# A change to a kernel

A Trainium2 kernel in raw Bass. Each change is traced through the code before it is run; then its result is given, and at the end why.

## The inputs

The reference program's inputs, by name, type and shape:

~~~text
x: float32 [4, 512, 512]
ctx_512: float32 [4, 512, 128]
L0_attn_Wq: float32 [512, 512]
L0_attn_Wk: float32 [512, 512]
L0_attn_Wv: float32 [512, 512]
L0_attn_Wo: float32 [512, 512]
L0_attn_gate: float32 [1, 16, 1, 1]
L0_xattn_Wq: float32 [128, 128]
L0_xattn_Wk: float32 [128, 128]
L0_xattn_gamma_raw: float32 []
L0_ffn_w_cls: float32 [64, 512]
L0_ffn_bias: float32 [64]
L0_ffn_w_gate_up: float32 [32, 512, 512]
L0_ffn_w_down: float32 [32, 256, 512]
L1_attn_w_q: float32 [512, 512]
L1_attn_w_k: float32 [512, 512]
L1_attn_w_v: float32 [512, 512]
L1_attn_w_o: float32 [512, 512]
L1_xattn_Wq: float32 [512, 512]
L1_xattn_Wkv_expand: float32 [1024, 128]
L1_xattn_Wout: float32 [512, 512]
L1_ffn_W1: float32 [2048, 512]
L1_ffn_W2: float32 [512, 2048]
L1_ffn_W3: float32 [2048, 512]
~~~

## The kernel

This version passes the check below. Parts that the changes do not touch are left out, as marked.

~~~python
from contextlib import ExitStack, contextmanager
from dataclasses import dataclass
import concourse.bass as bass
from concourse import mybir
ALU = mybir.AluOpType
ACT = mybir.ActivationFunctionType
AX = mybir.AxisListType
F32 = mybir.dt.float32
F32R = mybir.dt.float32r
BF16 = mybir.dt.bfloat16
I32 = mybir.dt.int32
U32 = mybir.dt.uint32
P = 128
B, S, D = 4, 512, 512
T = B * S
NT = S // P
NC = D // P
H, HD = 16, 32
HID = 2048
HC = P // HD
# ... lines 21 to 48 left out
def constants(nc, env):
    with semaphores(nc) as take, ExitStack() as ctx:
        done = take("const_done")
        copied = take("const_copied")
        block = ctx.enter_context(nc.Block())
        ident = env.ident
        @block.gpsimd
        def _(pool):
            pool.memset(ident[:], 0.0).then_inc(done, 1)
            pool.memset(env.minus_half[:], -0.5).then_inc(done, 1)
            pool.memset(env.blockmask[:], 1.0).then_inc(done, 1)
            pool.wait_ge(done, 3)
            mask = env.blockmask[:].rearrange("p (h w) -> p h w", w=HD + 1)
            pool.affine_select(out=mask, in_=mask, compare_op=ALU.is_ge, fill=0.0, base=0,
                               pattern=[[-HD, HC], [0, HD + 1]], channel_multiplier=1).then_inc(done, 1)
            pool.wait_ge(done, 4)
            pool.affine_select(out=mask, in_=mask, compare_op=ALU.is_ge, fill=0.0, base=HD - 1,
                               pattern=[[HD, HC], [0, HD + 1]], channel_multiplier=-1).then_inc(done, 1)
            pool.affine_select(out=ident[:], in_=ident[:], compare_op=ALU.not_equal, fill=1.0, base=0,
                               pattern=[[-1, P]], channel_multiplier=1).then_inc(done, 1)
        @block.vector
        def _(dve):
            dve.wait_ge(done, 6)
            dve.tensor_copy(env.ident_r[:], ident[:]).then_inc(copied, 1)
            dve.wait_ge(copied, 1)
def causal_masks(nc, qk, kq):
    with semaphores(nc) as take, ExitStack() as ctx:
# ... lines 76 to 87 left out
        def _(dve):
            dve.wait_ge(made, 3)
            dve.tensor_copy(qk[:], raw[:, 0, :]).then_inc(copied, 1)
            dve.tensor_copy(kq[:], raw[:, 1, :]).then_inc(copied, 1)
            dve.wait_ge(copied, 2)
def load_weights(nc, env, tag, jobs, also=None, sp_end=None, pool_aside=None, dve_aside=None):
    stages = [(n, r) for n, (w, _, _) in enumerate(jobs) for r in range(w.shape[0] // 512)]
    with semaphores(nc) as take, ExitStack() as ctx:
        sem = lambda n: take(f"{tag}_{n}")
# ... lines 97 to 105 left out
        def _(sp):
            for s, (n, r) in enumerate(stages):
                w = jobs[n][0]
                if s >= 2:
                    sp.wait_ge(turned, sum(1 for q, _ in banks if q <= s - 2))
# ... lines 111 to 139 left out
        def _(dve):
            for u, (s, c) in enumerate(banks):
# ... lines 142 to 146 left out
                else:
                    dve.wait_ge(high_done, sum(1 for q, _ in banks[:u + 1] if jobs[stages[q][0]][2] is not None))
# ... lines 149 to 152 left out
class Signal:
    def __init__(self, nc, sem, per, start=None):
        self.sem, self.per, self.start = sem, per, per if start is None else start
        if self.start:
            nc.sync.sem_inc(sem, self.start)
    def wait(self, eng, b, n):
        assert self.start + n > 0
        eng.wait_ge(self.sem, b * self.per + n + self.start)
def batches(eng, body):
    with eng.Fori(0, B - 1) as b:
        body(b, True)
    body(B - 1, False)
def attention_pairs(nc, env, tag, x_in, x_out, wq, wk, wv, wo, ctx_in=None, causal=False, routed=None):
    KC = NC if ctx_in is None else 1
    G = B * NC
    QUAD, PAIRS, STACKS, KROWS = HC, 2 * NT, 3, 3 * HD
    with semaphores(nc) as take, ExitStack() as ctx:
        def sb(name, shape, dtype=F32):
            return ctx.enter_context(nc.sbuf_tensor(f"{tag}_{name}", shape, dtype))
        def sem(name):
            return take(f"{tag}_{name}")
# ... lines 174 to 181 stand in the diff
        qk = sb("qk", [P, STACKS, 2, QUAD, S], F32R)
# ... lines 183 to 207 stand in the diff
                pool.indirect_dma_start(landing(b, j, k), None, routed.out_rows,
# ... lines 209 to 237 stand in the diff
            causal_masks(nc, causal_qk, causal_kq)
        xnT, oT = pair("xnT", [P, NC, S]), sb("oT", [P, NC, S])
        part = sb("part", [P, 4, S], F32R)
        v = sb("v", [P, 2, NT, D])
        probs = sb("probs", [P, 2, QUAD, S])
        res = sb("res", [P, 2, D])
# ... lines 244 to 250 stand in the diff
        NUM, SUMS = 6, 7
        turn = {}
# ... lines 253 to 258 left out
        def unit(g, s):
            kind, u = UNITS.get((g % NC, s), (None, 0))
            b = g // NC - 1 if kind == "o" else g // NC + 1
# ... lines 262 to 271 stand in the diff
                    place("kq", g, s)
                if has(g + 1):
                    place("qk", g + 1, s)
# ... lines 275 to 286 left out
        def banks(key, lo=0, hi=512):
            n = turn[key] % 3
            return ps[:, 2 * n:2 * n + 2, lo:hi]
        def bank(key, i, lo=0, hi=512, rows=P):
            return ps[0:rows, 2 * (turn[key] % 3) + i, lo:hi]
# ... lines 292 to 298 stand in the diff
        values_done, sums_done, values_out, sums_out = (sem(n) for n in ("values_done", "sums_done", "values_out", "sums_out"))
        rec_done, o_done, y_ready = (sem(n) for n in ("rec_done", "o_done", "y_ready"))
# ... lines 301 to 303 left out
        def wait_drained(eng, *key):
            eng.wait_ge(free(key), turn[key] // 3 + 1)
# ... lines 306 to 311 left out
        def _(sp):
            def stack(g):
                wait_drained(sp, "p", g)
                if g >= STACKS:
                    sp.wait_ge(kq_ready, PAIRS * (g - STACKS + 1))
                i = g % STACKS
                for r, pick in enumerate((slice(1, 3), slice(1, 4, 2), slice(0, 3, 2))):
                    for j in range(QUAD):
                        sp.dma_start(qk[r * HD:(r + 1) * HD, i, :, j, :].bitcast(F32),
                                     part[j * HD:(j + 1) * HD, pick, :].bitcast(F32)).then_inc(stack_in[i], 16)
            def load_residual(b, u):
                if 2 * b + u >= 1:
                    sp.wait_ge(res_out, 16 * (2 * b + u))
                sp.dma_start(res[:], x_pairs[b, u]).then_inc(res_in, 16)
# ... lines 326 to 348 stand in the diff
        @block.tensor
        def _(pe):
# ... lines 351 to 354 left out
            def scores_qk(g, s):
                t, w = s // 2, s % 2
                if s == 0:
                    pe.wait_ge(stack_in[g % STACKS], 16 * 3 * QUAD * (g // STACKS + 1))
                key, n = claim("qk", g, s), width(t)
                for i in range(2):
                    j = 2 * w + i
                    mm = pe.matmul(bank(key, i, 0, n), qk[0:KROWS, g % STACKS, 0, j, t * P:(t + 1) * P], qk[0:KROWS, g % STACKS, 1, j, 0:n],
# ... lines 363 to 366 left out
            def turn_maxima(g):
                wait_drained(pe, "qk", g, PAIRS - 1)
                key = claim("mx", g)
                pe.transpose(bank(key, 0, 0, P, NT * QUAD), negmax[:, g % 2, :], env.ident[:]).then_inc(mx_ready, 1)
# ... lines 371 to 401 left out
            def half(g, n):
# ... lines 403 to 406 left out
            def project(g):
# ... lines 408 to 412 left out
                for i, (w, src, n) in enumerate(((wqT, xnT, NC), (wkT, xnT if ctx_in is None else cT, KC))):
                    for dc in range(n):
                        mm = split_mm(pe, bank(key, i), [p[:, dc, c * P:(c + 1) * P] for p in w], [p[:, dc, :] for p in src], dc == 0, dc == n - 1)
                    mm.then_inc(p_ready, 1)
            def turn_x(b):
                for u in range(2):
                    key = claim("xT", b, u)
                    for i in range(2):
                        c = 2 * u + i
# ... lines 422 to 428 stand in the diff
                pe.wait_ge(ctx_loaded, 16 * (b + 1))
                for t in range(NT):
                    mm = pe.transpose(bank(key, 0, t * P, (t + 1) * P), ctx_sb[:, t, :], env.ident[:])
                mm.then_inc(cT_ready, 1)
            def values(b, u):
                key = claim("v", b, u)
                for i in range(2):
                    t = 2 * u + i
                    for dc in range(KC):
                        mm = split_mm(pe, bank(key, i), [p[:, dc, t * P:(t + 1) * P] for p in (xnT if ctx_in is None else cT)],
                                      [p[:, dc, :] for p in wvT], dc == 0, dc == KC - 1)
                mm.then_inc(v_ready, 1)
            def outputs(b, u):
                pe.wait_ge(o_done, NC * (b + 1))
                key = claim("o", b, u)
                for i in range(2):
                    t = 2 * u + i
                    for dc in range(NC):
                        mm = pe.matmul(bank(key, i), oT[:, dc, t * P:(t + 1) * P], woT[:, dc, :], start=dc == 0, stop=dc == NC - 1,
                                       skip_group_check=True)
# ... lines 449 to 455 stand in the diff
                    if has(g + 1):
                        scores_qk(g + 1, s)
                    if s >= 2 and has(g):
                        half(g, s - 2)
                    if s < 2 and has(g - 1):
                        half(g - 1, PAIRS - 2 + s)
# ... lines 462 to 475 left out
        def _(act):
# ... lines 477 to 489 left out
            for g in STEPS:
                for s in range(PAIRS):
# ... lines 492 to 505 left out
                    if kind == "x":
                        if ctx_in is not None:
                            act.wait_ge(cT_ready, b + 1)
                            act.copy(cT[0][:, 0, :], bank(("cT", b), 0)).then_inc(cT_hi, 1)
                        for i in range(2):
                            act.wait_ge(xT_ready, 2 * b + i + 1)
# ... lines 512 to 514 left out
                if has(g + 3):
                    if g + 3 >= 1:
                        act.wait_ge(stack_in[(g + 2) % STACKS], 16 * 3 * QUAD * ((g + 2) // STACKS + 1))
                    for i in range(2):
                        act.wait_ge(p_ready, 2 * (g + 3) + i + 1)
                        act.copy(part[:, 1 + i, :], bank(("p", g + 3), i)).then_inc(p_hi, 1)
        @block.vector
# ... lines 522 to 533 stand in the diff
                    dve.bn_aggr(mv[:, t, :], stats[:, t, :]).then_inc(stat, 1)
                dve.wait_ge(stat, 3 * NT * b + 2 * NT)
                for t in range(NT):
                    dve.tensor_scalar(mv[:, t, 1:2], mv[:, t, 1:2], EPS, None, ALU.add).then_inc(stat, 1)
# ... lines 538 to 546 stand in the diff
                dve.wait_ge(qk_ready, PAIRS * g + s + 1)
                if s == 0 and g >= 2:
                    dve.wait_ge(mx_ready, g - 1)
                dve.reduce_max(negmax[:, g % 2, :].rearrange("p (j t) -> p j t", t=NT)[:, 2 * w:2 * w + 2, t], banks(("qk", g, s), 0, width(t)), AX.X, negate=True).then_inc(free(("qk", g, s)), 1)
            def maxima_rows(g):
# ... lines 552 to 554 left out
                raw = bank(("mx", g), 0, 0, P, NT * QUAD)
# ... lines 556 to 558 left out
            def reciprocals(g, t):
                dve.wait_ge(sums_out, g + 1)
                dve.reciprocal(weighed[:, 1, t * P:(t + 1) * P], weighed[:, 1, t * P:(t + 1) * P]).then_inc(rec_done, 1)
# ... lines 562 to 575 stand in the diff
                    kind, b, u = unit(g, s)
                    if kind == "o":
                        dve.wait_ge(y_ready, 2 * b + u + 1)
                        dve.wait_ge(res_in, 16 * (2 * b + u + 1))
                        dve.tensor_tensor(res[:], banks(("o", b, u)), res[:], ALU.add).then_inc(free(("o", b, u)), 1)
                    if kind == "x":
                        if ctx_in is not None:
                            dve.wait_ge(cT_hi, b + 1)
                            dve.tensor_tensor(cT[1][:, 0, :], bank(("cT", b), 0), cT[0][:, 0, :].bitcast(F32), ALU.subtract).then_inc(free(("cT", b)), 1)
                        for i in range(2):
                            dve.wait_ge(xT_hi, 2 * b + i + 1)
                            dve.tensor_tensor(xnT[1][:, 2 * i:2 * i + 2, :], banks(("xT", b, i)), xnT[0][:, 2 * i:2 * i + 2, :].bitcast(F32),
                                              ALU.subtract).then_inc(free(("xT", b, i)), 1)
                if has(g + 1):
# ... lines 590 to 600 stand in the diff
                        statistics(b + 1)
                    else:
                        layernorm(b + 1)
                if c == 3 and b + 2 < B and routed is None:
                    statistics(b + 2)
        @block.gpsimd
        def _(pool):
            def rstds(b):
                pool.wait_ge(stat, 3 * NT * (b + 1))
                pool.tensor_tensor(rstd[:], mv[:, :, 1], env.minus_half[:, 0:NT], ALU.pow).then_inc(rstd_done, 1)
            def mask_diagonal(g, s):
                t, w = s // 2, s % 2
                wait_drained(pool, "kq", g, s)
                diagonal = probs[:, t % 2, 2 * w:2 * w + 2, t * P:(t + 1) * P]
# ... lines 615 to 623 stand in the diff
                if has(g - 1):
                    pool.wait_ge(rec_done, NT * g)
# ... lines 626 to 632 stand in the diff
                if routed is not None and g % NC == 0 and 1 <= g // NC + 1 < B:
                    rstds(g // NC + 1)
def attention_linear(nc, env, tag, x_in, x_out, wq, wk, wv, wo, gate):
    G = B * NC
    QUAD, PAIRS, STACKS, KROWS, LINS = HC, 2 * NT, 3, 3 * HD, 3
    CHUNKS = (0, 2, 1, 3)
    with semaphores(nc) as take, ExitStack() as ctx:
        def sb(name, shape, dtype=F32):
            return ctx.enter_context(nc.sbuf_tensor(f"{tag}_{name}", shape, dtype))
        def sem(name):
            return take(f"{tag}_{name}")
# ... lines 644 to 647 left out
        xs_in = sem("xs_in")
        x_tiles = x_in.rearrange("(b t p) d -> b p t d", p=P, t=NT)
        x_rows, out_rows = (ap.rearrange("(b t p) d -> b t p d", p=P, t=NT) for ap in (x_in, x_out))
        def xs(b):
            return v[:, b % 2]
        def load(sp, b):
            sp.dma_start(xs(b), x_tiles[b]).then_inc(xs_in, 16)
# ... lines 655 to 657 left out
        qk = sb("qk", [P, STACKS, 2, QUAD, S], F32R)
# ... lines 659 to 668 left out
        stats, mv, rstd, carrier = sb("stats", [P, NT, 6]), sb("mv", [P, NT, 2]), sb("rstd", [P, NT]), sb("carrier", [P, 1])
# ... lines 670 to 735 left out
        def bank(key, i, lo=0, hi=512, rows=P):
            return ps[0:rows, 2 * (turn[key] % 3) + i, lo:hi]
        drained = [sem(f"drained{i}") for i in range(3)]
        stack_in, mx_in = [sem(f"stack_in{i}") for i in range(STACKS)], sem("mx_in")
        res_in, res_out, const_in = sem("res_in"), sem("res_out"), sem("const_in")
        setup, gates, stat, rstd_done, xn_done = sem("setup"), sem("gates"), sem("stat"), sem("rstd_done"), sem("xn_done")
        xT_ready, xT_hi, p_ready, v_ready = sem("xT_ready"), sem("xT_hi"), sem("p_ready"), sem("v_ready")
# ... lines 743 to 751 left out
        def wait_drained(eng, *key):
            eng.wait_ge(free(key), turn[key] // 3 + 1)
# ... lines 754 to 796 left out
        def _(pe):
# ... lines 798 to 825 left out
            def weigh(g, t):
                at = chunk(g) * P
# ... lines 828 to 843 left out
            def half(g, n):
# ... lines 845 to 854 left out
            def memory(m):
                at = chunk(m) * P
# ... lines 857 to 870 left out
            def project(g):
                at = chunk(g) * P
# ... lines 873 to 1024 left out
        def _(dve):
# ... lines 1026 to 1073 left out
            def memory_out(m):
# ... lines 1075 to 1077 left out
                dve.tensor_tensor(heads(spare(m)[:, 1, 0:P]), heads(bank(("m", m), 1, 0, P)), mask, ALU.mult).then_inc(mem_done, 1)
                dve.tensor_tensor(heads(spare(m)[:, 1, P:2 * P]), bank(("m", m), 1, P, P + HD).rearrange("p (o w) -> p o w", o=1).to_broadcast([P, HC, HD]), mask,
                                  ALU.mult).then_inc(free(("m", m)), 1)
            def add_residual(b, t):
                dve.wait_ge(y_ready, NT * b + t + 1)
                dve.wait_ge(res_in, 16 * (NT * b + t + 1))
                dve.tensor_tensor(res[:], bank(("o", b, t), 0), res[:], ALU.add).then_inc(free(("o", b, t)), 1)
# ... lines 1085 to 1087 left out
            dve.memset(ones[:], 1.0).then_inc(setup, 1)
            dve.memset(qk[KROWS:KROWS + 2, :, 1].bitcast(F32), 1.0).then_inc(setup, 1)
# ... lines 1090 to 1092 left out
            for j in range(HC):
                quarter = slice(j * HD, (j + 1) * HD)
                dve.reciprocal(g_sig[quarter, :], gate_e[quarter, :].rearrange("p (c j) -> p j c", j=HC)[:, j, :]).then_inc(gates, 1)
            dve.wait_ge(gates, 2 + HC)
# ... lines 1097 to 1147 left out
        def _(pool):
            def rstds(b):
                pool.wait_ge(stat, 3 * NT * (b + 1))
                pool.tensor_tensor(rstd[:], mv[:, :, 1], env.minus_half[:, 0:NT], ALU.pow).then_inc(rstd_done, 1)
# ... lines 1152 to 1185 left out
                    rstds(b + 1)
def alloc_consts(nc, env, ctx):
# ... lines 1188 to 1194 stand in the diff
SLOTS = E_ROUTED * CAP
W_SCALE, W_EPS = 1.5, 1e-20
# ... lines 1197 to 1199 left out
def graph_and_router(nc, env, tag, x_in, x_out, ctx_in, wq, wk, gamma, w_cls, bias, slot_rows, none_row, slots, weights):
    with semaphores(nc) as take, ExitStack() as ctx:
        def sb(name, shape, dtype=F32):
            return ctx.enter_context(nc.sbuf_tensor(f"{tag}_{name}", shape, dtype))
        def sem(name):
            return take(f"{tag}_{name}")
        COUNTED = (2, 2, 2, 2)
        MOST = max(COUNTED)
        EXPONENT, MANTISSA = 8, 23
        TESTS = 1 + EXPONENT + MANTISSA
# ... lines 1210 to 1220 left out
        total, sign, offset, test, half, base = (sb(n, [P, 2, MOST]) for n in ("total", "sign", "offset", "test", "half", "base"))
        steps, powers = sb("steps", [P, 2, MOST, MANTISSA]), sb("powers", [P, MANTISSA])
        reached, spare, bound = sb("reached", [P, MOST]), sb("spare", [P, 3, MOST]), sb("bound", [P, MOST])
        work, top = sb("work", [P, 2, S]), sb("top", [P, NT, 8])
        xs, xo, xn = sb("xs", [P, NT, D]), sb("xo", [P, NT, D]), sb("xn", [P, 2, NT, D])
        stats, mv, rstd = (sb(n, [P, 2, NT, w]) for n, w in (("stats", 6), ("mv", 2), ("rstd", 1)))
        blend = sb("blend", [P, 3, NT])
        carrier, pool_carrier = sb("carrier", [P, 256]), sb("pool_carrier", [P, B])
# ... lines 1229 to 1232 left out
        before, ones = sb("before", [P, P], BF16), sb("ones", [P, P], BF16)
# ... lines 1234 to 1253 left out
        in_sem, zeroed, xs_in, stored = sem("in"), sem("zeroed"), sem("xs_in"), sem("stored")
        ctx_loaded = [sem(f"ctx_loaded{i}") for i in range(2)]
# ... lines 1256 to 1261 left out
        stat, rstd_done, blending, blended = ([sem(f"{n}{k}") for k in range(2)] for n in ("stat", "rstd_done", "blending", "blended"))
        added, added_T, xn_done = sem("added"), sem("added_T"), sem("xn_done")
# ... lines 1264 to 1277 left out
        def _(sp):
            x_tiles, out_tiles, ctx_tiles = (ap.rearrange("(b t p) d -> b p t d", p=P, t=NT) for ap in (x_in, x_out, ctx_in))
            sp.dma_start(w_raw[:, 0, :], wq).then_inc(in_sem, 16)
            sp.dma_start(w_raw[:, 1, :], wk).then_inc(in_sem, 16)
            sp.dma_start(cin[:, 0], ctx_tiles[0]).then_inc(ctx_loaded[0], 16)
# ... lines 1283 to 1285 left out
            sp.dma_start(cin[:, 1], ctx_tiles[1]).then_inc(ctx_loaded[1], 16)
            sp.dma_start(xs[:], x_tiles[0]).then_inc(xs_in, 16)
# ... lines 1288 to 1291 left out
            sp.dma_start(none_row, zeros[0:1, 0:D]).then_inc(zeroed, 16)
            for b in range(B):
                if b + 2 < B:
                    sp.wait_ge(turned, 3 * b + 1)
                    sp.dma_start(cin[:, b % 2], ctx_tiles[b + 2]).then_inc(ctx_loaded[b % 2], 16)
                if b + 1 < B:
                    sp.wait_ge(blended[0], NT * (b + 1))
                    sp.dma_start(xs[:], x_tiles[b + 1]).then_inc(xs_in, 16)
# ... lines 1300 to 1304 left out
        def _(pe):
            def queries_keys(b):
                pe.wait_ge(ctx_loaded[b % 2], 16 * (b // 2 + 1))
# ... lines 1308 to 1448 left out
        def _(dve):
# ... lines 1450 to 1484 left out
            def statistics(b, k, src):
                for t in range(NT):
                    dve.bn_stats(stats[:, k, t, :], src[:, t, :]).then_inc(stat[k], 1)
                at = (2 * NT + 1) * b
# ... lines 1489 to 1511 left out
            def exact_bounds(b):
                n, i = COUNTED[b], b % 2
                at, done = sum(COUNTED[:b]), 5 * b
# ... lines 1515 to 1565 left out
            def router(b, during_exp, at_end):
# ... lines 1567 to 1625 left out
                at = b * NT * TOPK
# ... lines 1627 to 1636 left out
        def _(pool):
# ... lines 1638 to 1642 left out
            def update(b, r, j):
# ... lines 1644 to 1660 left out
                else:
                    k, last = r - EXPONENT - 1, r == TESTS - 1
# ... lines 1663 to 1682 left out
            for k in range(MANTISSA):
                last = pool.memset(powers[:, k:k + 1], 2.0 ** -(k + 1))
# ... lines 1685 to 1707 left out
def experts(nc, env, tag, slot_rows, out_rows, w_gate_up, w_down, w2, w2_mixed):
# ... lines 1709 to 1711 left out
    PAIRS = E_ROUTED // 2
    with semaphores(nc) as take, ExitStack() as ctx:
        def sb(name, shape, dtype=F32):
            return ctx.enter_context(nc.sbuf_tensor(f"{tag}_{name}", shape, dtype))
# ... lines 1716 to 1725 left out
        STAGES = (HID // P).bit_length() - 1
# ... lines 1727 to 1750 left out
        def _(sp):
            def load(i, u):
                e = i * 2 + u
                turned[u].wait(sp, i, 0)
                sp.dma_start(rows[:, u], rows_dram[bass.ds(e, 1)].rearrange("e p t d -> (e p) t d")).then_inc(rows_in[u].sem, 16)
                gu_lo_done[u].wait(sp, i, 0)
                d_lo_done[u].wait(sp, i, 0)
                sp.dma_start(raw_gu[:, u], gu_dram[bass.ds(e, 1)].rearrange("e p c f -> (e p) c f")).then_inc(w_in[u].sem, 16)
                sp.dma_start(raw_d[:, u], d_dram[bass.ds(e, 1)].rearrange("e p c f -> (e p) c f")).then_inc(w_in[u].sem, 16)
# ... lines 1760 to 1792 left out
        def _(pe):
            def turn(i, u, after):
# ... lines 1795 to 1797 left out
                for c in range(NC):
                    for t in range(CT):
                        at = c * CAP + t * P
                        mm = pe.transpose(ps[:, at // 512, at % 512:at % 512 + P], rows[:, u, t, c * P:(c + 1) * P], env.ident[:])
                mm.then_inc(turned[u].sem, 1)
            def gate_up(i, u):
# ... lines 1804 to 1807 left out
                for f in range(F):
                    at = f * CAP
# ... lines 1810 to 1872 left out
        def _(dve):
# ... lines 1874 to 1892 left out
            def butterfly(n):
                row, stage, half = n // (2 * STAGES), n // 2 % STAGES, n % 2
# ... lines 1895 to 1920 left out
def network(nc, env, tag, x_in, x_mid, x_out, w1, w3, w2_mixed):
    HC2 = HID // P
    HALF = HC2 // 2
    with semaphores(nc) as take_outer, ExitStack() as ctx:
        def sb(name, shape, dtype=F32):
            return ctx.enter_context(nc.sbuf_tensor(f"{tag}_{name}", shape, dtype))
        w2_in = take_outer(f"{tag}_w2_in")
        xs = sb("xs", [P, NT, D])
# ... lines 1929 to 1931 left out
        xs_in = [Signal(nc, take_outer(f"{tag}_xs_in{half}"), 16) for half in range(2)]
# ... lines 1933 to 1940 left out
        for half in range(2):
# ... lines 1942 to 1944 left out
            with semaphores(nc) as take, ExitStack() as prep:
# ... lines 1946 to 1953 left out
                def _(pe):
# ... lines 1955 to 1962 left out
                    for k in range(HALF):
                        at = (half * HALF + k) * P
# ... lines 1965 to 2005 left out
def half_network(nc, env, tag, x_in, x_res, x_out, w1T, w3T, w2T, chunks, xs, xs_in):
    with semaphores(nc) as take, ExitStack() as ctx:
        def sb(name, shape, dtype=F32):
            return ctx.enter_context(nc.sbuf_tensor(f"{tag}_{name}", shape, dtype))
        def sem(name):
            return take(f"{tag}_{name}")
# ... lines 2012 to 2017 left out
        stats, mv, rstd, carrier = sb("stats", [P, NT, 6]), sb("mv", [P, NT, 2]), sb("rstd", [P, NT]), sb("carrier", [P, 1])
# ... lines 2019 to 2022 left out
        stat, rstd_done, xn_done = signal("stat", 3 * NT), signal("rstd_done", 1), signal("xn_done", NT)
        xT_ready, xT_hi, xT_lo = signal("xT_ready", NC), signal("xT_hi", NC), signal("xT_lo", NC)
# ... lines 2025 to 2029 left out
        def _(sp):
            def batch(x, b):
                return x.rearrange("(b t p) d -> b p t d", p=P, t=NT)[bass.ds(b, 1)].rearrange("b p t d -> (b p) t d")
            def body(b, more):
                out_sem.wait(sp, b, 0)
                sp.dma_start(res[:], batch(x_res, b)).then_inc(res_in.sem, 16)
                if more:
                    xT_ready.wait(sp, b, NC)
                    sp.dma_start(xs[:], batch(x_in, b + 1)).then_inc(xs_in.sem, 16)
# ... lines 2039 to 2043 left out
        def _(pe):
# ... lines 2045 to 2060 left out
            def body(b, more):
                hid_done.wait(pe, b, 0)
                for c in range(NC):
                    for t in range(NT):
                        if c == 0:
                            xn_done.wait(pe, b, t + 1)
                        mm = pe.transpose(ps[:, c, t * P:(t + 1) * P], xs[:, t, c * P:(c + 1) * P], env.ident[:])
                    mm.then_inc(xT_ready.sem, 1)
# ... lines 2069 to 2076 left out
        def _(act):
            def body(b, more):
                for c in range(NC):
                    xT_ready.wait(act, b, c + 1)
# ... lines 2081 to 2090 left out
        def _(dve):
            def layernorm(b):
                xs_in.wait(dve, b, 16)
                for t in range(NT):
                    dve.bn_stats(stats[:, t, :], xs[:, t, :]).then_inc(stat.sem, 1)
                stat.wait(dve, b, NT)
                dve.memset(carrier[:], 0.0)
                for t in range(NT):
                    dve.bn_aggr(mv[:, t, :], stats[:, t, :]).then_inc(stat.sem, 1)
                stat.wait(dve, b, 2 * NT)
                for t in range(NT):
                    dve.tensor_scalar(mv[:, t, 1:2], mv[:, t, 1:2], EPS, None, ALU.add).then_inc(stat.sem, 1)
                rstd_done.wait(dve, b, 1)
                for t in range(NT):
                    dve.tensor_scalar(xs[:, t, :], xs[:, t, :], mv[:, t, 0:1], rstd[:, t:t + 1],
                                      ALU.subtract, ALU.mult).then_inc(xn_done.sem, 1)
# ... lines 2107 to 2124 left out
        def _(pool):
            def rstds(b):
                stat.wait(pool, b, 3 * NT)
                pool.tensor_tensor(rstd[:], mv[:, :, 1], env.minus_half[:, 0:NT], ALU.pow).then_inc(rstd_done.sem, 1)
# ... lines 2129 to 2131 left out
def decoder(nc, arg, out):
    env = Env()
    env.cos, env.sin, env.hadamard = arg["cos"], arg["sin"], arg["hadamard"]
    x = arg["x"].rearrange("b s d -> (b s) d")
    context = arg["ctx_512"].rearrange("b s d -> (b s) d")
    steps = [nc.dram_tensor(f"x_after_{n}", [T, D], F32).ap()
             for n in ("attn0", "graph", "experts", "attn1", "cross", "half")]
    w2_mixed = nc.dram_tensor("w2_mixed", [D, HID], F32).ap()
    slot_rows = nc.dram_tensor("slot_rows", [SLOTS, D], F32).ap()
# ... lines 2141 to 2149 stand in the diff
            graph_and_router(nc, env, "gr", steps[0], steps[1], context, arg["L0_xattn_Wq"], arg["L0_xattn_Wk"],
                             arg["L0_xattn_gamma_raw"], arg["L0_ffn_w_cls"], arg["L0_ffn_bias"], slot_rows,
                             out_rows[SLOTS:SLOTS + 1, :], slots, weights)
            experts(nc, env, "ex", slot_rows, out_rows[0:SLOTS, :], arg["L0_ffn_w_gate_up"], arg["L0_ffn_w_down"], arg["L1_ffn_W2"], w2_mixed)
            attention_pairs(nc, env, "a1", steps[1], steps[3], arg["L1_attn_w_q"], arg["L1_attn_w_k"], arg["L1_attn_w_v"], arg["L1_attn_w_o"],
                            routed=Routed(steps[2], out_rows, slots, weights))
        wkv = arg["L1_xattn_Wkv_expand"]
        attention_pairs(nc, env, "c1", steps[3], steps[4], arg["L1_xattn_Wq"], wkv[0:D, :], wkv[D:2 * D, :], arg["L1_xattn_Wout"],
                  ctx_in=context, causal=True)
        network(nc, env, "ff", steps[4], steps[5], out.rearrange("b s d -> (b s) d"),
                arg["L1_ffn_W1"], arg["L1_ffn_W3"], w2_mixed)
_INS = ["x", "ctx_512", "L0_attn_Wq", "L0_attn_Wk", "L0_attn_Wv", "L0_attn_Wo", "L0_attn_gate", "L0_xattn_Wq",
# ... lines 2162 to 2169 left out
def kernel(**inputs):
# ... lines 2171 to 2175 left out
    arrays, arg = {}, {}
# ... lines 2177 to 2179 left out
    for name, a in given.items():
        arrays[f"in_{name}_dram"] = a
        arg[name] = nc.dram_tensor(f"in_{name}_dram", a.shape, _mybir.dt.from_np(a.dtype), kind="ExternalInput").ap()
# ... lines 2183 to 2186 left out
~~~

## The check

Each version is built for the chip and then run in the instruction-level simulator with its race detector on. The run must end, and the outputs must be finite and agree with the reference within bounds. A version can fail by a data race, a semaphore race, a deadlock, NaN or inf, wrong values, a read of memory that it has not written, or a refusal by the build. The simulator fills memory that was never written with NaN and refuses most reads of bytes that still belong to an earlier tile. The race detector takes semaphore waits and drains, with what follows from them, as order. Queue order serves between TensorE's matmuls and transposes, except in the row-tile case below; on another engine it does not order a compute instruction's write after an earlier compute instruction's read, whatever the distance. It also counts as data races, when nothing orders them, two engines on one PSUM bank and 32-partition quadrant, reads included; two matmuls from different row tiles of one tiling mode into one bank and quadrant; and two Pool instructions in which different Q7 cores both read or both write the same 16 partitions, the cores being counted from each operand's start partition. A wait on an engine's compute instruction covers its earlier compute instructions. Most reads of SBUF or PSUM bytes last written under another tensor's name are refused, padding included.

## Change 1, to the kernel above

~~~diff
--- before.py
+++ after.py
@@ -174,8 +174,9 @@
         def pair(name, shape):
             return sb(f"{name}_hi", shape, F32R), sb(f"{name}_lo", shape, F32R)
         wqT, wkT, wvT, woT = pair("wq", [P, NC, D]), pair("wk", [P, KC, D]), pair("wv", [P, KC, D]), sb("wo", [P, NC, D])
-        xs = sb("xs", [P, NT, D])
-        xs_in, ctx_loaded = sem("xs_in"), sem("ctx_loaded")
+        XS = 1 if routed is None else 2
+        xs_all = sb("xs", [P, XS, NT, D])
+        xs_in, ctx_loaded = [sem(f"xs_in{i}") for i in range(XS)], sem("ctx_loaded")
         x_tiles = x_in.rearrange("(b t p) d -> b p t d", p=P, t=NT)
         x_pairs = (x_in if routed is None else routed.x_sum).rearrange("(b u t p) d -> b u p t d", p=P, t=2, u=2)
         out_pairs = x_out.rearrange("(b u t p) d -> b u p t d", p=P, t=2, u=2)
@@ -183,25 +184,37 @@
         if ctx_in is not None:
             ctx_sb = sb("ctx_sb", [P, NT, L])
             ctx_tiles = ctx_in.rearrange("(b t p) d -> b p t d", p=P, t=NT)
+        def xs(b):
+            return xs_all[:, b % XS]
+        def xs_loaded(eng, b):
+            eng.wait_ge(xs_in[b % XS], 16 * (b // XS + 1))
         def load(sp, b):
-            sp.dma_start(xs[:], x_tiles[b]).then_inc(xs_in, 16)
+            sp.dma_start(xs(b), x_tiles[b]).then_inc(xs_in[b % XS], 16)
             if ctx_in is not None:
                 sp.dma_start(ctx_sb[:], ctx_tiles[b]).then_inc(ctx_loaded, 16)
         if routed is not None:
-            GROUP, UNITS_B, GOT = TOPK // 2, 2 * NT, 2
-            got, pool_carrier, add_carrier = sb("got", [P, GOT, GROUP, D]), sb("pool_carrier", [P, UNITS_B * B]), sb("add_carrier", [P, B])
+            GROUP, GOT = 2, 3
+            UNITS_T = TOPK // GROUP
+            UNITS_B = UNITS_T * NT
+            got, pool_carrier, add_carrier = sb("got", [P, GOT, GROUP, D]), sb("pool_carrier", [P, UNITS_B * B]), sb("add_carrier", [P, NT * B])
             got_first, got_in = [sem(f"got_first{j}") for j in range(UNITS_B)], [sem(f"got_in{i}") for i in range(GOT)]
             added, sum_out = sem("added"), sem("sum_out")
-            sum_tiles = routed.x_sum.rearrange("(b t p) d -> b p t d", p=P, t=NT)
+            sum_rows = routed.x_sum.rearrange("(b t p) d -> b t p d", p=P, t=NT)
+            stats, stat = sb("stats", [P, NT, 6]), sem("stat")
         def landing(b, j, k):
+            row = GROUP * j + k
             if b or j >= UNITS_B - GOT:
                 return got[:, j % GOT, k, :]
-            i, half, h = j // 2, j % 2, k
-            return qk[:, i, half, h, :].bitcast(F32)
+            if row >= 2 * STACKS * QUAD:
+                return xs(1)[:, row - 2 * STACKS * QUAD, :]
+            return qk[:, row // (2 * QUAD), row // QUAD % 2, row % QUAD, :].bitcast(F32)
+        def fills(b, j):
+            return sum(1 for n in range(UNITS_B * (b - 1) + j) if n % UNITS_B % GOT == j % GOT)
         def gather(pool, b, j):
             at = (UNITS_B * b + j) * GROUP
             if b > 1 or b == 1 and j >= GOT:
-                pool.wait_ge(added, at - (GOT - 1) * GROUP)
+                last = max(n for n in range(UNITS_B * b + j) if n % UNITS_B % GOT == j % GOT)
+                pool.wait_ge(added, GROUP * (last + 1))
             if b or j == 0:
                 pool.tensor_tensor(pool_carrier[:, UNITS_B * b + j:UNITS_B * b + j + 1], env.minus_half[:, 0:1], env.minus_half[:, 0:1], ALU.mult)
             for k in range(GROUP):
@@ -209,29 +222,37 @@
                                         bass.IndirectOffsetOnAxis(routed.slots[:, at + k:at + k + 1], 0)
                                         ).then_inc(got_in[j % GOT] if b else got_first[j], 16)
         def add_rows(dve, b, j):
-            n, t = UNITS_B * b + j, j // 2
+            n, t = UNITS_B * b + j, j // UNITS_T
             if j == 0:
-                dve.wait_ge(xs_in, 16 * (b + 1))
+                xs_loaded(dve, b)
             if b:
-                dve.wait_ge(got_in[j % GOT], 16 * GROUP * ((n - UNITS_B) // GOT + 1))
+                dve.wait_ge(got_in[j % GOT], 16 * GROUP * (fills(b, j) + 1))
             else:
                 dve.wait_ge(got_first[j], 16 * GROUP)
             for k in range(GROUP):
                 at = n * GROUP + k
                 if at:
                     dve.wait_ge(added, at)
-                dve.scalar_tensor_tensor(out=xs[:, t, :], in0=landing(b, j, k), scalar=routed.weights[:, at:at + 1], in1=xs[:, t, :],
+                dve.scalar_tensor_tensor(out=xs(b)[:, t, :], in0=landing(b, j, k), scalar=routed.weights[:, at:at + 1], in1=xs(b)[:, t, :],
                                          op0=ALU.mult, op1=ALU.add).then_inc(added, 1)
-        def store_sum(sp, b):
-            sp.wait_ge(added, GROUP * UNITS_B * (b + 1))
-            sp.dma_start(sum_tiles[b], xs[:]).then_inc(sum_out, 16)
+            if j % UNITS_T == UNITS_T - 1:
+                dve.wait_ge(added, GROUP * (n + 1))
+                dve.memset(add_carrier[:, n // UNITS_T:n // UNITS_T + 1], 0.0)
+                dve.bn_stats(stats[:, t, :], xs(b)[:, t, :]).then_inc(stat, 1)
+        def store_sum(sp, b, t):
+            sp.wait_ge(added, GROUP * (UNITS_B * b + UNITS_T * (t + 1)))
+            sp.dma_start(sum_rows[b, t], xs(b)[:, t, :]).then_inc(sum_out, 16)
+        def store_first(sp):
+            for t in range(NT):
+                store_sum(sp, 0, t)
         def gather_first(pool):
             for j in range(UNITS_B):
                 gather(pool, 0, j)
         def add_first(dve, u):
-            if u % 2:
-                add_rows(dve, 0, u // 2)
-        hooks = {} if routed is None else dict(sp_end=lambda sp: store_sum(sp, 0), pool_aside=gather_first, dve_aside=add_first)
+            LAG = 4
+            for j in range(UNITS_B)[u - LAG:u - LAG + 1] if LAG <= u < UNITS_B - 1 else range(u - LAG, UNITS_B) if u == UNITS_B - 1 else ():
+                add_rows(dve, 0, j)
+        hooks = {} if routed is None else dict(sp_end=store_first, pool_aside=gather_first, dve_aside=add_first)
         load_weights(nc, env, f"{tag}_w", [(wq, *wqT), (wk, *wkT), (wv, *wvT), (wo, woT, None)], also=lambda sp: load(sp, 0), **hooks)
         if causal:
             causal_qk, causal_kq = sb("causal_qk", [P, P], F32R), sb("causal_kq", [P, P], F32R)
@@ -244,7 +265,9 @@
         weighed = sb("weighed", [P, 2, S])
         ones = sb("ones", [P, HD])
         negmax, mrow = sb("negmax", [P, 2, NT * QUAD]), sb("mrow", [NT * QUAD, 2, P], F32R)
-        stats, mv, rstd, carrier = sb("stats", [P, NT, 6]), sb("mv", [P, NT, 2]), sb("rstd", [P, NT]), sb("carrier", [P, 1])
+        mv, rstd, carrier = sb("mv", [P, NT, 2]), sb("rstd", [P, NT]), sb("carrier", [P, 1])
+        if routed is None:
+            stats, stat = sb("stats", [P, NT, 6]), sem("stat")
         if ctx_in is not None:
             cT = pair("cT", [P, 1, S])
         ps = ctx.enter_context(nc.psum_tensor(f"{tag}_ps", [P, 8, 512], F32))
@@ -262,10 +285,12 @@
             return (kind, b, u) if 0 <= b < B else (None, b, u)
         def reciprocal_part(s):
             return s - 2 if 2 <= s < 2 + NT else None
-        SUMS_AT = {(2, "end"): (0, 1), (3, "end"): (2, 3), (0, "mid"): (4, 5), (0, "end"): (6, 7)}
+        SUMS_AT = {1: 0, 6: 1, "mid_end": 2, "end": 3}
         def sums_at(g, when):
-            b = (g + 2) // NC + 1
-            return [(b, j) for j in SUMS_AT.get((g % NC, when), ())] if routed is not None and 1 <= b < B else []
+            b = (g + 3) // NC + 1
+            if routed is None or when not in SUMS_AT or not 1 <= b < B:
+                return []
+            return [(b, UNITS_T * ((g + 3) % NC) + SUMS_AT[when])]
         for g in STEPS:
             for s in range(PAIRS):
                 if has(g):
@@ -292,7 +317,7 @@
         drained = [sem(f"drained{i}") for i in range(3)]
         stack_in, mx_in = [sem(f"stack_in{i}") for i in range(STACKS)], sem("mx_in")
         res_in, res_out = sem("res_in"), sem("res_out")
-        setup, stat, rstd_done, xn_done = sem("setup"), sem("stat"), sem("rstd_done"), sem("xn_done")
+        setup, rstd_done, xn_done = sem("setup"), sem("rstd_done"), sem("xn_done")
         xT_ready, xT_hi, p_ready, p_hi, v_ready = sem("xT_ready"), sem("xT_hi"), sem("p_ready"), sem("p_hi"), sem("v_ready")
         qk_ready, kq_ready, mx_ready, mx_hi = sem("qk_ready"), sem("kq_ready"), sem("mx_ready"), sem("mx_hi")
         masked = sem("masked")
@@ -326,23 +351,29 @@
             def store(b, u):
                 wait_drained(sp, "o", b, u)
                 sp.dma_start(out_pairs[b, u], res[:]).then_inc(res_out, 16)
+            if routed is not None:
+                load(sp, 1)
             for g in STEPS:
                 b, c = g // NC, g % NC
                 if c == 2 and 0 <= b < B:
                     if routed is not None:
-                        sp.wait_ge(sum_out, 16 * (b + 1))
+                        sp.wait_ge(sum_out, 16 * NT * (b + 1))
                     load_residual(b, 0)
-                if c == 0 and routed is not None and 1 <= b + 1 < B:
-                    store_sum(sp, b + 1)
                 if c == 1 and b >= 1:
                     store(b - 1, 0)
                     load_residual(b - 1, 1)
                     store(b - 1, 1)
-                if c == 1 and b + 2 < B:
+                for n, j in sums_at(g, "end"):
+                    store_sum(sp, n, j // UNITS_T)
+                if routed is None and c == 1 and b + 2 < B:
                     sp.wait_ge(xT_ready, 2 * (b + 2))
                     if ctx_in is not None:
                         sp.wait_ge(cT_ready, b + 2)
                     load(sp, b + 2)
+                if routed is not None and c == 3 and 2 <= b + 3 < B:
+                    sp.wait_ge(xT_ready, 2 * (b + 2))
+                    sp.wait_ge(sum_out, 16 * NT * (b + 2))
+                    load(sp, b + 3)
                 if has(g + 3):
                     stack(g + 3)
             sp.wait_ge(res_out, 16 * 2 * B)
@@ -422,7 +453,7 @@
                         for t in range(NT):
                             if c == 0:
                                 pe.wait_ge(xn_done, NT * b + t + 1)
-                            mm = pe.transpose(bank(key, i, t * P, (t + 1) * P), xs[:, t, c * P:(c + 1) * P], env.ident[:])
+                            mm = pe.transpose(bank(key, i, t * P, (t + 1) * P), xs(b)[:, t, c * P:(c + 1) * P], env.ident[:])
                     mm.then_inc(xT_ready, 1)
             def turn_context(b):
                 key = claim("cT", b)
@@ -449,7 +480,7 @@
                 mm.then_inc(y_ready, 1)
             for g in STEPS:
                 if g == 0:
-                    pe.wait_ge(setup, 2)
+                    pe.wait_ge(setup, 1 + STACKS)
                 for s in range(PAIRS):
                     if has(g):
                         scores_kq(g, s)
@@ -522,12 +553,9 @@
         def _(dve):
             def statistics(b):
                 if routed is None:
-                    dve.wait_ge(xs_in, 16 * (b + 1))
-                else:
-                    dve.wait_ge(added, GROUP * UNITS_B * (b + 1))
-                    dve.memset(add_carrier[:, b:b + 1], 0.0)
-                for t in range(NT):
-                    dve.bn_stats(stats[:, t, :], xs[:, t, :]).then_inc(stat, 1)
+                    xs_loaded(dve, b)
+                    for t in range(NT):
+                        dve.bn_stats(stats[:, t, :], xs(b)[:, t, :]).then_inc(stat, 1)
                 dve.wait_ge(stat, 3 * NT * b + NT)
                 dve.memset(carrier[:], 0.0)
                 for t in range(NT):
@@ -538,9 +566,9 @@
             def layernorm(b):
                 dve.wait_ge(rstd_done, b + 1)
                 if routed is not None:
-                    dve.wait_ge(sum_out, 16 * (b + 1))
-                for t in range(NT):
-                    dve.tensor_scalar(xs[:, t, :], xs[:, t, :], mv[:, t, 0:1], rstd[:, t:t + 1],
+                    dve.wait_ge(sum_out, 16 * NT * (b + 1))
+                for t in range(NT):
+                    dve.tensor_scalar(xs(b)[:, t, :], xs(b)[:, t, :], mv[:, t, 0:1], rstd[:, t:t + 1],
                                       ALU.subtract, ALU.mult).then_inc(xn_done, 1)
             def maxima(g, s):
                 t, w = s // 2, s % 2
@@ -562,14 +590,13 @@
             statistics(0)
             layernorm(0)
             dve.memset(ones[:], 1.0).then_inc(setup, 1)
-            dve.memset(qk[KROWS:KROWS + 2, :, 1].bitcast(F32), 1.0).then_inc(setup, 1)
             for g in STEPS:
                 for s in range(PAIRS):
                     if has(g + 1):
                         maxima(g + 1, s)
                     if reciprocal_part(s) is not None and has(g - 1):
                         reciprocals(g - 1, reciprocal_part(s))
-                    for b, j in sums_at(g, "mid") if s == PAIRS - 2 else []:
+                    for b, j in sums_at(g, s):
                         add_rows(dve, b, j)
                     if routed is not None and (g % NC, s) == (1, 2) and 1 <= g // NC + 1 < B:
                         layernorm(g // NC + 1)
@@ -590,11 +617,13 @@
                     maxima_rows(g + 1)
                 if has(g + 3):
                     for i in range(2):
-                        for b, j in sums_at(g, "end")[i:i + 1]:
+                        for b, j in sums_at(g, ("mid_end", "end")[i]):
                             add_rows(dve, b, j)
                         dve.wait_ge(p_hi, 2 * (g + 3) + i + 1)
                         low = dve.tensor_tensor(part[:, 3 * i, :], bank(("p", g + 3), i), part[:, 1 + i, :].bitcast(F32), ALU.subtract)
                     low.then_inc(free(("p", g + 3)), 1)
+                if g < 0:
+                    dve.memset(qk[KROWS:KROWS + 2, g % STACKS, 1].bitcast(F32), 1.0).then_inc(setup, 1)
                 b, c = g // NC, g % NC
                 if c == 0 and 1 <= b + 1 < B:
                     if routed is not None:
@@ -615,9 +644,10 @@
                 pool.affine_select(out=diagonal, in_=diagonal, compare_op=ALU.is_ge, fill=0.0, base=0,
                                    pattern=[[0, 2], [1, P]], channel_multiplier=-1).then_inc(masked, 1)
             rstds(0)
+            for b, j in sums_at(1 - NC, 1) + sums_at(1 - NC, 6):
+                gather(pool, b, j)
             for g in STEPS:
-                late = bool(sums_at(g, "mid"))
-                for b, j in sums_at(g, "mid" if late else "end"):
+                for b, j in sums_at(g, "mid_end"):
                     gather(pool, b, j)
                 for s in range(PAIRS if causal and has(g) else 0):
                     mask_diagonal(g, s)
@@ -626,7 +656,7 @@
                     if g - 1 >= NC:
                         pool.wait_ge(y_ready, 2 * ((g - 1) // NC))
                     pool.tensor_tensor(oT[:, (g - 1) % NC, :], weighed[:, 0, :], weighed[:, 1, :], ALU.mult).then_inc(o_done, 1)
-                for b, j in sums_at(g, "end") if late else []:
+                for b, j in sums_at(g, "end") + sums_at(g + 1, 1) + sums_at(g + 1, 6):
                     gather(pool, b, j)
                 if routed is None and g % NC == 3 and g // NC + 2 < B:
                     rstds(g // NC + 2)
@@ -1188,7 +1218,6 @@
     def sb(name, shape, dtype=F32):
         return ctx.enter_context(nc.sbuf_tensor(name, shape, dtype))
     env.ident, env.ident_r = sb("ident", [P, P]), sb("ident_r", [P, P], F32R)
-    env.blockmask = sb("blockmask", [P, HC * (HD + 1)])
     env.minus_half = sb("minus_half", [P, NT])
 E_ROUTED, E_ALL, TOPK = 32, 64, 8
 CAP = 256
@@ -2141,9 +2170,10 @@
     out_rows = nc.dram_tensor("out_rows", [SLOTS + 1, D], F32).ap()
     with ExitStack() as ctx:
         alloc_consts(nc, env, ctx)
-        constants(nc, env)
-        attention_linear(nc, env, "a0", x, steps[0], arg["L0_attn_Wq"], arg["L0_attn_Wk"], arg["L0_attn_Wv"], arg["L0_attn_Wo"],
-                         arg["L0_attn_gate"])
+        with nc.sbuf_tensor("blockmask", [P, HC * (HD + 1)], F32) as env.blockmask:
+            constants(nc, env)
+            attention_linear(nc, env, "a0", x, steps[0], arg["L0_attn_Wq"], arg["L0_attn_Wk"], arg["L0_attn_Wv"], arg["L0_attn_Wo"],
+                             arg["L0_attn_gate"])
         with ExitStack() as moe:
             slots = moe.enter_context(nc.sbuf_tensor("slots", [P, B * NT * TOPK], I32))
             weights = moe.enter_context(nc.sbuf_tensor("weights", [P, B * NT * TOPK], F32))
~~~

### Trace

1. Hunks in order.
   - `xs` becomes `xs_all` with `XS` = 2 copies when routed, and `xs_in` becomes a list.
   - `load`, `landing`, `fills`, `gather` and `add_rows`: `GROUP` 4→2, `GOT` 2→3, `UNITS_B` 8→16. Rows 24 and 25 land in `xs(1)`. `bn_stats` moves into `add_rows`.
   - `store_sum` works per tile, and `add_first` gets a lag of 4.
   - `stats` and `stat` are taken early when routed.
   - `SUMS_AT` spreads four units over every step.
   - SP: `load(sp, 1)`, moved `store_sum`, new load at c == 3.
   - PE: `setup` wait 2→1+STACKS. DVE: the ones-row memset is split per stack.
   - Pool: gather placement. `blockmask` becomes scoped.

2. First batch landing. `qk` has 3·2·4 = 24 rows of 512. j = 0..12 gives rows 0..25: 0..23 map to `qk[:, row // 8, row // 4 % 2, row % 4]`, and 24, 25 map to `xs(1)[:, 0..1]`. j = 13, 14, 15 use got slots 1, 2, 0. All are disjoint, and `xs(1)` is first loaded by `load(sp, 1)` in the following block, after DVE has finished adding. Each unit has its own `got_first[j]`, waited at 32 for two gathers.

3. Does `add_first` cover all 16 units? The old form used odd u up to `u // 2` = 7, so u runs 0..15. Now u = 4 gives j = 0, u = 14 gives j = 10, and u = 15 gives 11..15. `store_first` waits for `added` 8, 16, 24, 32, and 16 units of two give 32. The gathers of batch 0 contain no wait, so no cycle forms.

4. Slots in later batches. (1,0..2) need no wait. (1,3) uses slot 0: last n = 16, wait `added` 34, which is the end of unit 16. (2,0) uses slot 0: earlier users of batch 1 are j = 0,3,6,9,12,15, so last n = 31 and the wait is 64, the whole of batch 1. `fills(2,0)` = 6, so DVE waits 16·2·7 = 224 on `got_in[0]`, counting those six and this one. (2,1) has last j = 13, wait 60. The irregular wrap 15→0 within slot 0 is handled by both formulas.

5. Can the placement deadlock? `gather(pool, b, j) for ... sums_at(1 - NC, 1)` indicates a first step of -3. Pool issues (1,0),(1,1), then in step -3 unit 2, then 3, 4, 5. Unit 3 waits for unit 0 (DVE s = 1), unit 4 for unit 1 (s = 6), unit 5 for unit 2 (`mid_end`). In step -2 unit 6 waits for unit 3, the end of step -3. None waits for an add that needs a later gather. At g = 5, the `mid_end` gather precedes the oT product. The `end` gather follows it, needing `rec_done` (s = 2..5) and `y_ready` 2. DVE meets its `end` add only after all its s parts. The exact s of the output unit is in left-out lines, but the pool and DVE order above puts only the `end` add, of the adds in that same step, behind the product.

6. `sums_at` range: g = -3..0 is batch 1, 1..4 batch 2, 5..8 batch 3. All lie where `has(g + 3)` holds (g+3 up to 11), so no `mid_end` or `end` unit is dropped. DVE order is s = 1, 6, mid_end, end: j rises by one each time.

7. Does the early `bn_stats` upset `stat`? Batch 0: 4 in the weight block, then `statistics(0)` waits 4, 8, and Pool waits 12. Batch 1 adds 4 over steps -3..0, reaching 16 = 12·1+4, and ends at 24. At g = 1 the first tile of batch 2 makes 25, and its write to `stats[:, 0]` follows the wait on `3 * NT * b + 2 * NT` = 20, which covers the `bn_aggr` reads. `rstds(1)` waits 24 in Pool step 0, after gathers whose largest wait is 64, met before `statistics(1)`. No circle. The reads of `xs` by `bn_stats` follow `dve.wait_ge(added, GROUP * (n + 1))`.

8. Two-copy `xs`. `load(sp, 1)` sets `xs_in[1]` to 16. At g = -1, load(2) refills copy 0 after `xT_ready` 2 and `sum_out` 64: both transposes of batch 0 and all its stores are over. add_rows(2,0) at g = 1 waits 32 on `xs_in[0]`. At g = 3, load(3) waits `xT_ready` 4 and `sum_out` 128. Could increments of batch 2's stores meet that 128? DVE's `layernorm(1)` waits 128 at g = 1, s = 2, before the end add that releases store_sum(2,0). So 128 is reached by batch 1 alone. Likewise 64 is reached by `layernorm(0)` before the step loop.

9. SP order. At g = 0, store_sum(1,3) waits `added` 64, then `stack(3)`. DVE releases the p banks after the same add, so the store delays nothing circularly. `layernorm(1)` at g = 1 needs this store, already issued in SP step 0. At g = 5 the output stores precede store_sum(3,0), while `layernorm(2)` needs stores up to (2,3) of step 4. Stores read tile t while DVE writes t+1: disjoint.

10. Ones rows. g = -3,-2,-1 gives `g % STACKS` = 0,1,2, so `setup` reaches 1+3 = 4 and PE waits 4 at g = 0, before the first `scores_kq`. `scores_qk` reads only `0:KROWS`, so at g = -1 it does not touch rows 96..97. The stack DMAs write partitions 0..95. The DVE memset starts at partition 96 in SBUF, an ordinary write. Any ACT wait on `setup` is in left-out lines.

11. Space, routed call, bytes per partition: weights 57344, xs 16384, got 12288, qk 49152, xnT 16384, oT 8192, part 8192, v 16384, probs 16384, res 4096, weighed 4096; sum 208896. Small ones: ones 128, negmax 128, mrow 1024, stats 96, mv 32, rstd 32, carrier 32, pool_carrier 256, add_carrier 64, idents 1024, minus_half 32, slots 512, weights 512 = 3872. The total is 212768. The Trainium skill's SBUF page gives 224 KiB less 16 KiB of descriptor scratch, 212992. It fits narrowly, and only because `blockmask` (528) is gone. The printed allocations appear complete for this call.

12. `blockmask` scope: `constants` and `attention_linear` both lie inside the `with`, and `slots` is allocated afterwards and written before the gathers read it. The unrouted call has `XS` = 1, where `16 * (b // XS + 1)` is the old count, and `stats` is still taken after `load_weights`.

13. `pool_carrier` has 64 columns for indices to 63, and `add_carrier` has 16 for `n // 4` to 15. Each weight index reaches 127 of 128. `t = j // UNITS_T` matches eight columns a tile.

14. Weighing: no fault was followed to a failure. The riskiest new access is the DMA refill of `xs(b + 1)` by `load(sp, b + 3)`, closed by `sp.wait_ge(xT_ready, 2 * (b + 2))` with the `sum_out` wait. The thinnest margin is SBUF space. The forecast is a pass.

Verdict before the run: it passes the check (chance of passing: 85 in 100).

### Result

The version passed the check. It also gave the right result on a Trainium2 chip.

## Why change 1 passed

A near version deadlocked:

~~~text
DeadlockException: Deadlock detected!
simulate(): machine quiescent with 42 timeline(s) still parked — deadlock:
  core 0 I-10896: parked on SemWait { wait: SyncWait { sync_type: semaphore, id: 122, ant_name: Some("a1_added"), wait_mode: sem_ge_imm, wait_value: Some(72), wait_reg: None }, receive_overhead_ns: 0 }
  core 0 I-11454: parked on SemWait { wait: SyncWait { sync_type: semaphore, id: 125, ant_name: Some("a1_drained0"), wait_mode: sem_ge_imm, wait_value: Some(14), wait_reg: None }, receive_overhead_ns: 29 }
[cut]
~~~

From that version to this one:

~~~diff
--- before.py
+++ after.py
@@ -366,11 +366,13 @@
                 for n, j in sums_at(g, "end"):
                     store_sum(sp, n, j // UNITS_T)
-                if c == 1 and b + 2 < B and (routed is None or b >= 0):
-                    sp.wait_ge(xT_ready, 2 * (b + 4 - XS))
+                if routed is None and c == 1 and b + 2 < B:
+                    sp.wait_ge(xT_ready, 2 * (b + 2))
                     if ctx_in is not None:
                         sp.wait_ge(cT_ready, b + 2)
-                    if routed is not None:
-                        sp.wait_ge(sum_out, 16 * NT * (b + 1))
                     load(sp, b + 2)
+                if routed is not None and c == 3 and 2 <= b + 3 < B:
+                    sp.wait_ge(xT_ready, 2 * (b + 2))
+                    sp.wait_ge(sum_out, 16 * NT * (b + 2))
+                    load(sp, b + 3)
                 if has(g + 3):
                     stack(g + 3)
~~~

The easiest place to break is the order on SP between refilling a copy of `xs` and storing sums made in it. `add_rows(dve, 2, 0)` runs at g = 1, s = 1, and `xs_loaded` waits for 32 on `xs_in[0]`, which only `load(sp, 2)` supplies.

In the near version that load stood at g = 1, behind `store_sum(sp, n, j // UNITS_T)`. For batch 2, tile 0, this store waits for `added` at 2·(16·2 + 4) = 72. DVE could not pass 64 without the load, and SP could not reach the load without 72. The message shows a wait on `a1_added` for 72. It names no engine, but SP's store is likely: Pool's own wait for 72 lies behind its wait for 66. The wait on `a1_drained0` is likely a consequence.

The passing version loads batch 2 at g = -1, through `c == 3 and 2 <= b + 3 < B`, and batch 3 at g = 3, each two steps before its first add. The earlier refill stays safe through `xT_ready` at 2 and 4 and `sum_out` at 64 and 128: the old batch is transposed and stored. The rule comes from the code: a queue that waits for a sum and itself issues the load that the sum needs must issue that load first.

The trace in hindsight. The forecast was right. Step 8 decided it: load(2) at g = -1, add_rows(2,0) at g = 1, load(3) at g = 3, with `sum_out` 64 and 128 each met by the right batch. It tested the refill against older readers, but did not state the opposite risk, that a load issued after `store_sum(2,0)` closes a circle at `added` 72. Step 9 looked at SP order only for other waits.

The space sum in step 11 recounts to 212768, but its completeness rests on left-out lines and on assumed padding; the accepted build settles that the kernel fits, not the size of the margin. Steps 5 and 10 also left lines unseen; the pass settles that no deadlock follows from them.

To carry over. When a per-batch store is split per tile and interleaved with prefetches on one queue, check that each batch's load is issued before the first store that waits for a sum made from it, as well as after the old batch's last reader.
